# Start-up reordering: expert folding, attention transpose and aggregated-bias rows on the tensor and scalar engines

A Trainium2 kernel in raw Bass, reviewed for correctness before it was run.

## The reference

~~~python
import numpy as np
import jax
import jax.numpy as jnp
def _softmax(x, axis=-1):
    return jax.nn.softmax(x, axis=axis)
def _gelu(x):
    return jax.nn.gelu(x, approximate=True)
def _silu(x):
    return jax.nn.silu(x)
def _sigmoid(x):
    return jax.nn.sigmoid(x)
def _layernorm(x, axis=-1, eps=1e-05):
    m = jnp.mean(x, axis=axis, keepdims=True)
    v = jnp.var(x, axis=axis, keepdims=True)
    return (x - m) / jnp.sqrt(v + eps)
def _scatter_add(tgt, idx, src, axis=0):
    return tgt.at[idx].add(src)
def _segment_sum(src, seg, n):
    return jax.ops.segment_sum(src, seg, n)
kernel_name = 'mk_adaln_ffn_d1_seqx_r8_42eab4'
def setup_inputs(seed: int=0):
    np.random.seed(seed)
    _w = jnp.asarray
    def _rec_inputs():
        import jax
        import jax.numpy as jnp
        _rk = jax.random.key(seed)
        x = -0.000125 + 0.9999 * jax.random.normal(jax.random.fold_in(_rk, 1), (64, 32, 512), jnp.float32)
        _lenS = 32 - jax.random.randint(jax.random.fold_in(_rk, 7), (64,), 0, max(1, 32 // 4) + 1, jnp.int32)
        _lenS2 = 32 - jax.random.randint(jax.random.fold_in(_rk, 8), (64,), 0, max(1, 32 // 4) + 1, jnp.int32)
        cond_128 = 0.0061147 + 1.02565 * jax.random.normal(jax.random.fold_in(_rk, 11), (64, 128), jnp.float32)
        return (x, cond_128)
    x, cond_128 = _rec_inputs()
    def _L0_cond_setup():
        import jax, jax.numpy as jnp
        import numpy as np
        K = 8
        T = 1.0
        D_EMBD = 128
        IN_C = 32
        OUT_C = 32
        BS = 32
        H = 512
        HID = 128
        key = jax.random.key(seed)
        ks = jax.random.split(key, 10)
        s = lambda fan_in: 1.0 / np.sqrt(fan_in)
        return {'x': jax.random.normal(ks[0], (BS, IN_C, H), dtype=jnp.float32), 'embedding': jax.random.normal(ks[1], (BS, D_EMBD), dtype=jnp.float32), 'W0': jax.random.normal(ks[2], (D_EMBD, HID), dtype=jnp.float32) * s(D_EMBD), 'b0': jnp.zeros((HID,), dtype=jnp.float32), 'W1': jax.random.normal(ks[3], (HID, HID), dtype=jnp.float32) * s(HID), 'b1': jnp.zeros((HID,), dtype=jnp.float32), 'W2': jax.random.normal(ks[4], (HID, K), dtype=jnp.float32) * s(HID), 'b2': jnp.zeros((K,), dtype=jnp.float32), 'weight': jax.random.normal(ks[5], (K, OUT_C, IN_C, 1), dtype=jnp.float32) * s(IN_C), 'bias_k': jax.random.normal(ks[6], (K, OUT_C), dtype=jnp.float32) * 0.1}
    _L0_cond_all = _L0_cond_setup()
    _L0_cond_in = {k: v for k, v in _L0_cond_all.items() if k in ('W0', 'b0', 'W1', 'b1', 'W2', 'b2', 'weight', 'bias_k')}
    del _L0_cond_all
    def _L0_ffn_setup():
        import jax, jax.numpy as jnp
        import numpy as np
        HID, INT, LAT, NE, K = (512, 1024, 256, 8, 2)
        LN_EPS = 1e-05
        def _layernorm(x, gamma, beta):
            mu = jnp.mean(x, axis=-1, keepdims=True)
            var = jnp.var(x, axis=-1, keepdims=True)
            return (x - mu) * jax.lax.rsqrt(var + LN_EPS) * gamma + beta
        key = jax.random.key(seed)
        ks = jax.random.split(key, 8)
        s = lambda d: 1.0 / np.sqrt(d)
        return {'hidden_states': jax.random.normal(ks[0], (4, 256, HID), jnp.float32), 'gate_w': jax.random.normal(ks[1], (HID, NE), jnp.float32) * s(HID), 'up_w': jax.random.normal(ks[2], (HID, INT), jnp.float32) * s(HID), 'down_w': jax.random.normal(ks[3], (INT, HID), jnp.float32) * s(INT), 'fc1_w': jax.random.normal(ks[4], (HID, LAT), jnp.float32) * s(HID), 'fc2_w': jax.random.normal(ks[5], (LAT, HID), jnp.float32) * s(LAT), 'expert_w': jax.random.normal(ks[6], (LAT, LAT), jnp.float32), 'ln_gamma': jnp.ones((HID,), jnp.float32), 'ln_beta': jnp.zeros((HID,), jnp.float32)}
    _L0_ffn_all = _L0_ffn_setup()
    _L0_ffn_in = {k: v for k, v in _L0_ffn_all.items() if k in ('gate_w', 'up_w', 'down_w', 'fc1_w', 'fc2_w', 'expert_w', 'ln_gamma', 'ln_beta')}
    del _L0_ffn_all
    return {'x': x, 'cond_128': cond_128, 'L0_cond_W0': _L0_cond_in['W0'], 'L0_cond_b0': _L0_cond_in['b0'], 'L0_cond_W1': _L0_cond_in['W1'], 'L0_cond_b1': _L0_cond_in['b1'], 'L0_cond_W2': _L0_cond_in['W2'], 'L0_cond_b2': _L0_cond_in['b2'], 'L0_cond_weight': _L0_cond_in['weight'], 'L0_cond_bias_k': _L0_cond_in['bias_k'], 'L0_ffn_gate_w': _L0_ffn_in['gate_w'], 'L0_ffn_up_w': _L0_ffn_in['up_w'], 'L0_ffn_down_w': _L0_ffn_in['down_w'], 'L0_ffn_fc1_w': _L0_ffn_in['fc1_w'], 'L0_ffn_fc2_w': _L0_ffn_in['fc2_w'], 'L0_ffn_expert_w': _L0_ffn_in['expert_w'], 'L0_ffn_ln_gamma': _L0_ffn_in['ln_gamma'], 'L0_ffn_ln_beta': _L0_ffn_in['ln_beta']}
def reference(x, cond_128, L0_cond_W0, L0_cond_b0, L0_cond_W1, L0_cond_b1, L0_cond_W2, L0_cond_b2, L0_cond_weight, L0_cond_bias_k, L0_ffn_gate_w, L0_ffn_up_w, L0_ffn_down_w, L0_ffn_fc1_w, L0_ffn_fc2_w, L0_ffn_expert_w, L0_ffn_ln_gamma, L0_ffn_ln_beta):
    import jax
    import jax.numpy as jnp
    def _L0_cond_ref(x, embedding, W0, b0, W1, b1, W2, b2, weight, bias_k):
        import jax, jax.numpy as jnp
        import numpy as np
        K = 8
        T = 1.0
        D_EMBD = 128
        IN_C = 32
        OUT_C = 32
        BS = 32
        H = 512
        HID = 128
        h = jax.nn.gelu(embedding @ W0 + b0, approximate=False)
        h = jax.nn.gelu(h @ W1 + b1, approximate=False)
        att = jax.nn.softmax((h @ W2 + b2) / T, axis=-1)
        agg_w = jnp.einsum('bk,koi->boi', att, weight[..., 0])
        agg_b = att @ bias_k
        out = jnp.einsum('boi,bih->boh', agg_w, x) + agg_b[:, :, None]
        return out
    def _L0_ffn_ref(hidden_states, gate_w, up_w, down_w, fc1_w, fc2_w, expert_w, ln_gamma, ln_beta):
        import jax, jax.numpy as jnp
        import numpy as np
        HID, INT, LAT, NE, K = (512, 1024, 256, 8, 2)
        LN_EPS = 1e-05
        def _layernorm(x, gamma, beta):
            mu = jnp.mean(x, axis=-1, keepdims=True)
            var = jnp.var(x, axis=-1, keepdims=True)
            return (x - mu) * jax.lax.rsqrt(var + LN_EPS) * gamma + beta
        logits = jnp.einsum('bsh,he->bse', hidden_states, gate_w)
        routing_weights, selected_experts = jax.lax.top_k(logits, K)
        h = jax.nn.relu(jnp.einsum('bsh,hi->bsi', hidden_states, up_w)) ** 2
        shared_out = jnp.einsum('bsi,ih->bsh', h, down_w)
        x_latent = jnp.einsum('bsh,hl->bsl', hidden_states, fc1_w)
        expert_out = jnp.einsum('bsl,lm->bsm', x_latent, expert_w)
        moe_out = expert_out * jnp.sum(routing_weights, axis=-1, keepdims=True)
        routed_out = jnp.einsum('bsl,lh->bsh', moe_out, fc2_w)
        return _layernorm(shared_out + routed_out, ln_gamma, ln_beta)
    x = x + _L0_ffn_ref(_L0_cond_ref(x, cond_128, L0_cond_W0, L0_cond_b0, L0_cond_W1, L0_cond_b1, L0_cond_W2, L0_cond_b2, L0_cond_weight, L0_cond_bias_k), L0_ffn_gate_w, L0_ffn_up_w, L0_ffn_down_w, L0_ffn_fc1_w, L0_ffn_fc2_w, L0_ffn_expert_w, L0_ffn_ln_gamma, L0_ffn_ln_beta)
    return x
_drawn_inputs = setup_inputs
def setup_inputs(seed=0):
    import zlib
    import numpy as np
    out = dict(_drawn_inputs(seed))
    spreads = {'L0_cond_b0': (0.0, 0.1),
     'L0_cond_b1': (0.0, 0.1),
     'L0_cond_b2': (0.0, 0.1),
     'L0_ffn_ln_gamma': (1.0, 0.2),
     'L0_ffn_ln_beta': (0.0, 0.1)}
    factors = {}
    for name, (base, spread) in spreads.items():
        noise = np.random.default_rng([zlib.crc32(name.encode()), seed]).standard_normal(out[name].shape)
        drawn = base * np.exp(spread * noise) if base else spread * noise
        out[name] = jnp.asarray(drawn.astype(out[name].dtype))
    for name, factor in factors.items():
        out[name] = (out[name] * factor).astype(out[name].dtype)
    return out
~~~

## The kernel before

This version passed the check below.

Parts that the change does not touch are left out, as marked.

~~~python
import concourse.bass as bass
from concourse import mybir
from contextlib import ExitStack
def adaln_ffn_kernel(
    nc: bass.Bass,
    x: bass.AP,
    mlp: bass.AP,
    kernels: bass.AP,
    latents: bass.AP,
    experts: bass.AP,
    up_w: bass.AP,
    down_w: bass.AP,
    affine: bass.AP,
    out: bass.AP,
):
    fp32 = mybir.dt.float32
    f32r = mybir.dt.float32r
    ALU = mybir.AluOpType
    ACT = mybir.ActivationFunctionType
    AX = mybir.AxisListType
    NB, C, HID = x.shape
    D = mlp.shape[0]
    K = mlp.shape[1] - NB - 2 * D - 2
    LO, K2 = slice(0, K), 2 * K
    ONE_BITS = 0x3F800000
    INT = up_w.shape[1]
    LAT = experts.shape[0]
    NE = latents.shape[1] - LAT
    P = 128
    G = P // C
    NT = NB // G
    TB = 4
    TOK = TB * P
    NBLK = NT // TB
    HC, IC, LC = HID // P, INT // P, LAT // P
    FIRST, REST = slice(0, LAT + HID // 2), slice(LAT + HID // 2, LAT + HID)
    EPS = 1e-5
    WB = 4
    UP_COLS = [(0, 1), (1, 1), (2, 2), (4, 2), (6, 2)]
    DNC = IC // 4
    UP_BANK = [m % WB for m in range(IC)]
    LAT_BANK = [0, 1]
    GATE_BANK = 2
    MIX_BANK = [3, 5, 7, 0]
# ... lines 45 to 52 left out
    aggb_dram = nc.dram_tensor("aggb_dram", (NB * C,), fp32).ap()
    ctx = ExitStack()
    with ctx:
        def sb(name, shape, dt=fp32):
            return ctx.enter_context(nc.sbuf_tensor(name, shape, dt))
        def sem(name):
            return ctx.enter_context(nc.semaphore(name))
# ... lines 60 to 64 left out
        fc1_lo = sb("fc1_lo", [P, HC, LAT], f32r)
        q_hi = sb("q_hi", [P, LC, HID], f32r)
        q_lo = sb("q_lo", [P, LC, HID], f32r)
        h_hi = sb("h_hi", [P, HC, TOK], f32r)
        h_lo = sb("h_lo", [P, HC, TOK], f32r)
        sq_hi = sb("sq_hi", [P, IC, TOK], f32r)
        sq_lo = sb("sq_lo", [P, IC, TOK], f32r)
        lat_hi = sb("lat_hi", [P, LC, TOK], f32r)
        lat_lo = sb("lat_lo", [P, LC, TOK], f32r)
        x_cur = sb("x_cur", [P, TB, HID])
        h_full = sb("h_full", [P, 2, TOK])
# ... lines 76 to 97 left out
        gate_raw = latents_sb[:, :, LAT:LAT + NE]
        experts_sb = sb("experts_sb", [P, LC, LAT + HID])
        expert_T = experts_sb[:, :, 0:LAT]
        fc2_raw = experts_sb[:, :, LAT:LAT + HID]
# ... lines 102 to 111 left out
        bias_sb = sb("bias_sb", [K2, C + K])
        bias_raw = bias_sb[:, 0:C]
        idle = sb("idle", [P, P], f32r)
        sel_g = sb("sel_g", [NB, G])
# ... lines 116 to 122 left out
        att = sb("att", [NB, 2, K])
        att_T = sb("att_T", [K2, NB])
        first_terms = relu_sq[:, :, :].rearrange("p a (t o k) -> p (a t) o k", o=C, k=K)
        next_terms = y_buf[:, :, :].rearrange("p a (t o k) -> p (a t) o k", o=C, k=K)
# ... lines 127 to 131 left out
        att_bias = y_buf[0:K2, 0, 0:TOK]
        aggb_rows = sb("aggb_rows", [NB, C])
        h_sum = [h_full[:, 0, :], h_full[:, 1, :], experts_sb[:, 0, 0:TOK], experts_sb[:, 1, 0:TOK]]
        gate_rows = sb("gate_rows", [P, TB, C])
# ... lines 136 to 141 left out
        ps = ctx.enter_context(nc.psum_tensor("ps", [P, 8, TOK], fp32))
        H1 = ps[:, 4, 0:2 * NB].rearrange("p (a b) -> p a b", a=2)
        H2 = ps[:, 4, 2 * NB:4 * NB].rearrange("p (a b) -> p a b", a=2)
        LOGIT = ps[0:NB, 2, 0:K]
        ATT_T = ps[0:K2, 4, 256:256 + NB]
        ATT_P = ps[:, 1, 0:NT * K].rearrange("p (t k) -> p t k", k=K)
        IDLE = ps[:, 0, 0:2 * P].rearrange("p (a n) -> p a n", a=2)
        GATE = ps[:, GATE_BANK, 0:P].rearrange("p (t r) -> p t r", t=TB)
        FIRST_BIAS = ps[:, 1, :]
        AGGB_ROWS = ps[0:NB, 0, 2 * P:2 * P + C]
        Q = [ps[:, 6, :], ps[:, 7, :]]
        SPREAD = ps[:, 3, 0:P]
        LAST = slice((TB - 1) * P, TB * P)
# ... lines 155 to 162 left out
        weight_loaded = sem("weight_loaded")
        bias_loaded = sem("bias_loaded")
        experts_loaded = [sem(f"experts_loaded{i}") for i in range(LC + 1)]
        x_loaded = sem("x_loaded")
        first_x_loaded = sem("first_x_loaded")
# ... lines 168 to 184 left out
        attT_done = sem("attT_done")
        attT_copied = sem("attT_copied")
        sel_g_ready = sem("sel_g_ready")
        sel_ready = sem("sel_ready")
# ... lines 189 to 203 left out
        attb_lo_ready = sem("attb_lo_ready")
        rows_done = sem("rows_done")
        rows_copied = sem("rows_copied")
        rows_stored = sem("rows_stored")
        aggb_loaded = sem("aggb_loaded")
# ... lines 209 to 259 left out
        def _(sp):
            sp.dma_start(mlp_sb[:, 0:NB + D], mlp[:, 0:NB + D]).then_inc(mlp_loaded[0], 16)
            sp.dma_start(mlp_sb[:, NB + D:], mlp[:, NB + D:]).then_inc(mlp_loaded[1], 16)
            for m in range(LC):
                sp.dma_start(experts_sb[:, m, FIRST], experts_v[:, m, FIRST]).then_inc(experts_loaded[m], 16)
            sp.dma_start(experts_sb[:, :, REST], experts_v[:, :, REST]).then_inc(experts_loaded[LC], 16)
            sp.dma_start(x_cur[:, 0:2, :], x_v[:, 0:2, :]).then_inc(first_x_loaded, 16)
            sp.dma_start(x_cur[:, 2:TB, :], x_v[:, 2:TB, :]).then_inc(x_loaded, 16)
# ... lines 268 to 270 left out
            sp.dma_start(latents_sb[:, :, :], latents_v).then_inc(latents_loaded, 16)
            sp.wait_ge(rows_copied, 1)
            sp.dma_start(aggb_dram.rearrange("(b o) -> b o", o=C), aggb_rows[:, :]).then_inc(rows_stored, 16)
            sp.dma_start(affine_sb[:, :, :], affine.partition_broadcast(P)).then_inc(affine_loaded, 16)
            sp.wait_ge(rows_stored, 16)
# ... lines 276 to 303 left out
        def _(pool):
# ... lines 305 to 311 left out
            nc.gpsimd.tensor_copy(weight_T[:, :, :], weight_t.rearrange("p (k o) -> p o k", o=C)
                                  ).then_inc(weightT_copied, 1)
            pool.wait_ge(bias_loaded, 16)
            pool.wait_ge(attT_copied, 1)
            for part in (0, 1):
                cols = slice(part * TOK // 2, (part + 1) * TOK // 2)
                seqs = slice(part * TOK // C // 2, (part + 1) * TOK // C // 2)
                nc.gpsimd.tensor_tensor(
                    att_bias[:, cols].rearrange("k (b o) -> k b o", o=C),
                    att_T[:, seqs].unsqueeze(2).to_broadcast([K2, TOK // C // 2, C]),
                    bias_raw.unsqueeze(1).to_broadcast([K2, TOK // C // 2, C]),
                    ALU.mult).then_inc(attb_ready, 1)
            pool.wait_ge(attb_ready, 2)
            for part in (0, 1):
                cols = slice(part * TOK // 2, (part + 1) * TOK // 2)
                pool.wait_ge(attb_hi_ready[part], 1)
                nc.gpsimd.tensor_tensor(bias_parts[LO, cols], att_bias[LO, cols], bias_parts[LO, cols].bitcast(fp32),
                                        ALU.subtract).then_inc(attb_lo_ready, 1)
            second = slice(P, 2 * P)
            pool.wait_ge(up_hi_ready, 2)
            nc.gpsimd.tensor_tensor(up_lo[:, :, second], up_raw[:, :, second], up_hi[:, :, second].bitcast(fp32),
                                    ALU.subtract).then_inc(up_lo1_ready, 1)
            def next_mix(b):
                pool.wait_ge(mix_done, HC * (b + 1))
                pool.wait_ge(xbeta_ready, b + 1)
                pool.wait_ge(next_agg_ready, b + 1)
                nc.gpsimd.tensor_tensor(mix[:, :, :].rearrange("p t (g o) -> p t g o", g=G),
                                        agg[:, bass.ds((b + 1) * TB, TB), :].unsqueeze(2).to_broadcast([P, TB, G, C]),
                                        own_seq[:, :].unsqueeze(1).unsqueeze(3).to_broadcast([P, TB, G, C]),
                                        ALU.mult).then_inc(mix_ready, 1)
            def x_plus_beta(b):
                pool.wait_ge(x_loaded, 16 * (b + 1))
                pool.wait_ge(final_done, TB * b)
                nc.gpsimd.tensor_tensor(x_beta, x_cur[:, :, :],
                                        beta_b.unsqueeze(1).to_broadcast([P, TB, HID]),
                                        ALU.add).then_inc(xbeta_ready, 1)
            def inverse_deviations(b):
                for t in range(TB):
                    pool.wait_ge(mv_done, 2 * (TB * b + t + 1))
                    nc.gpsimd.tensor_tensor(rstd[:, :], mv[:, 1:2], half[:, :], ALU.pow).then_inc(rstd_done, 1)
            pool.wait_ge(affine_loaded, 16)
            pool.wait_ge(own_seq_ready, 1)
            next_mix(0)
            pool.wait_ge(mix_ready, 1)
            inverse_deviations(0)
            with pool.Fori(1, NBLK - 1) as b:
                x_plus_beta(b)
                next_mix(b)
                pool.wait_ge(mix_ready, b + 1)
                inverse_deviations(b)
            x_plus_beta(NBLK - 1)
            inverse_deviations(NBLK - 1)
        @block.scalar
        def _(act):
            act.dma_start(weight_raw[:, :, :], weight_v).then_inc(weight_loaded, 16)
            act.dma_start(bias_sb[:, :], kernels[0:K2, C * C:]).then_inc(bias_loaded, 16)
            act.wait_ge(dve_const, 2)
            nc.scalar.activation(warm[:, :], warm[:, :], ACT.Gelu).then_inc(warmed, 1)
            act.wait_ge(mlp_loaded[1], 16)
            act.wait_ge(h1_done, 1)
            nc.scalar.activation(hid1[:, :], H1[:, 0, :], ACT.Gelu, bias=b0_sb).then_inc(gelu_done, 1)
            act.wait_ge(h2_done, 1)
            nc.scalar.activation(hid2[:, :], H2[:, 0, :], ACT.Gelu, bias=b1_sb).then_inc(gelu_done, 1)
            act.wait_ge(warmed, 1)
            nc.scalar.activation(warm[:, :], warm[:, :], ACT.Exp).then_inc(warmed, 1)
            act.wait_ge(logit_done, 1)
            act.wait_ge(max_done, 1)
            nc.scalar.activation(att_exp[:, :], LOGIT, ACT.Exp, bias=neg_max[:, :],
                                 accum_out=exp_sum[:, :]).then_inc(exp_done, 1)
            act.wait_ge(inv_done, 1)
            nc.scalar.mul(att[:, :, :], att_exp[:, :].unsqueeze(1).to_broadcast([NB, 2, K]),
                          exp_inv[:, 0:1]).then_inc(att_done, 1)
            act.wait_ge(attT_done, 1)
            nc.scalar.copy(att_T[:, :], ATT_T).then_inc(attT_copied, 1)
            def split_up(i):
                m, n = UP_COLS[i]
                cols = slice(m * P, (m + n) * P)
                act.wait_ge(up_loaded[i], 16)
                nc.scalar.copy(up_hi[:, :, cols], up_raw[:, :, cols]).then_inc(up_hi_ready, n)
            def q_high(lc):
                act.wait_ge(q_done, lc + 1)
                nc.scalar.copy(q_hi[:, lc, :], Q[lc]).then_inc(q_hi_ready, 1)
            def mix_high(b):
                for c in range(HC):
                    act.wait_ge(h_ready, HC * (b - 1) + c + 1)
                    nc.scalar.copy(h_hi[:, c, :], h_sum[c]).then_inc(h_hi_ready, 1)
            def first_mix_high(c):
                act.wait_ge(h_kept, c + 1)
                nc.scalar.copy(h_hi[:, c, :], h_sum[c]).then_inc(h_hi_ready, 1)
            def bias_high(part):
                cols = slice(part * TOK // 2, (part + 1) * TOK // 2)
                act.wait_ge(attb_ready, part + 1)
                nc.scalar.copy(bias_parts[:, cols], att_bias[:, cols]).then_inc(attb_hi_ready[part], 1)
            act.wait_ge(const_ready, 3)
            bias_high(0)
            bias_high(1)
            act.wait_ge(rows_done, 1)
            nc.scalar.copy(aggb_rows[:, :], AGGB_ROWS).then_inc(rows_copied, 1)
            act.wait_ge(first_terms_ready, 2)
            nc.scalar.copy(att_P[:, :, :], ATT_P).then_inc(attP_copied, 1)
            split_up(0)
            act.wait_ge(bias_spread, 1)
            nc.scalar.copy(agg_b[:, 0:TOK], FIRST_BIAS).then_inc(bias_copied, 1)
            split_up(1)
            first_mix_high(0)
            first_mix_high(1)
            split_up(2)
            first_mix_high(2)
            first_mix_high(3)
            for i in range(3, len(UP_COLS)):
                split_up(i)
            act.wait_ge(latents_loaded, 16)
            nc.scalar.copy(fc1_hi[:, :, :], fc1_raw).then_inc(fc1_hi_ready, 1)
            def relu_square(b, m):
                act.wait_ge(up_done, IC * b + m + 1)
                wait_past(act, sq_lo_ready, IC * b + max(m - 1, 0))
                nc.scalar.activation(relu_sq[:, m % 2, :], ps[:, UP_BANK[m], :], ACT.Relu).then_inc(relu_done, 1)
                act.wait_ge(relu_done, IC * b + m + 1)
                nc.scalar.activation(relu_sq[:, m % 2, :], relu_sq[:, m % 2, :], ACT.Square).then_inc(square_done, 1)
            def latent_gate(b):
                for lc in range(LC):
                    act.wait_ge(lat_done, LC * b + lc + 1)
                    nc.scalar.copy(lat_hi[:, lc, :], ps[:, LAT_BANK[lc], :]).then_inc(lat_hi_ready, 1)
                act.wait_ge(gate_done, G * (b + 1))
                nc.scalar.copy(gate_rows[:, :, :], GATE).then_inc(gate_copied, 1)
            def scale_routed(b, tiles=TB):
                act.wait_ge(top2_done, b + 1)
                for t in range(tiles):
                    act.wait_ge(routed_done, TB * b + t + 1)
                    wait_past(act, final_done, TB * b + max(t - 1, 0))
                    nc.scalar.mul(y_buf[:, t % 2, :], routed(t), top2[:, t:t + 1]).then_inc(scaled_done, 1)
            def down_high(i):
                ks = slice(i * DNC, (i + 1) * DNC)
                act.wait_ge(down_loaded[i], 16)
                nc.scalar.copy(down_hi[:, ks, :], down_raw[:, ks, :]).then_inc(down_hi_ready, 1)
            for m in range(IC):
                relu_square(0, m)
                if m == 3:
                    down_high(0)
                    down_high(1)
                if m in (4, 5):
                    down_high(m - 2)
                if m in (6, 7):
                    q_high(m - 6)
            latent_gate(0)
            mix_high(1)
            scale_routed(0)
            with act.Fori(1, NBLK - 1) as b:
                for m in range(IC):
                    relu_square(b, m)
                latent_gate(b)
                mix_high(b + 1)
                scale_routed(b)
            for m in range(IC):
                relu_square(NBLK - 1, m)
            latent_gate(NBLK - 1)
            act.wait_ge(gate_turned, NBLK)
            act.wait_ge(spread_done, 1)
            nc.scalar.copy(spread_sb, SPREAD).then_inc(spread_copied, 1)
            for lc in range(LC):
                act.wait_ge(lat_scaled_ready, lc + 1)
                nc.scalar.copy(lat_hi[:, lc, LAST], lat_scaled[:, lc, :]).then_inc(last_hi_ready, 1)
            scale_routed(NBLK - 1, TB - 1)
        @block.vector
        def _(dve):
            nc.vector.memset(idle[:, :].bitcast(mybir.dt.uint32), ONE_BITS).then_inc(dve_const, 1)
            nc.vector.memset(warm[:, :], 0.0).then_inc(dve_const, 1)
            nc.vector.memset(ones[:, :].bitcast(mybir.dt.uint32), ONE_BITS).then_inc(dve_const, 1)
            dve.wait_ge(const_ready, 1)
            nc.vector.tensor_reduce(sel_g[:, :], ident[0:NB, 0:NB].rearrange("b (t g) -> b g t", g=G), AX.X,
                                    ALU.add).then_inc(sel_g_ready, 1)
            nc.vector.tensor_reduce(in_tile[:, :], ident[0:NB, 0:NB].rearrange("b (t g) -> b t g", g=G), AX.X,
                                    ALU.add).then_inc(sel_g_ready, 1)
            nc.vector.tensor_reduce(own_seq[:, :], ident[:, :].rearrange("p (g o) -> p g o", g=G), AX.X,
                                    ALU.add).then_inc(own_seq_ready, 1)
            dve.wait_ge(sel_g_ready, 1)
            nc.vector.tensor_copy(sel[0:NB, :, :], sel_g[:, :].unsqueeze(2).to_broadcast([NB, G, C])).then_inc(sel_ready, 1)
            nc.vector.memset(sel[NB:P, :, :], 0.0).then_inc(padded, 1)
            nc.vector.memset(att_tiles[NB:P, :, :], 0.0).then_inc(padded, 1)
            dve.wait_ge(weight_loaded, 16)
            for g in range(G):
                nc.vector.transpose(weight_t[g * C:(g + 1) * C, :],
                                    weight_raw[:, :, :].rearrange("o k i -> o (k i)")).then_inc(weight_t_ready, 1)
            dve.wait_ge(logit_done, 1)
            nc.vector.tensor_reduce(neg_max[:, :], LOGIT, AX.X, ALU.max, negate=True).then_inc(max_done, 1)
            dve.wait_ge(exp_done, 1)
            nc.vector.reciprocal(exp_inv[:, :], exp_sum[:, :]).then_inc(inv_done, 1)
            dve.wait_ge(inv_done, 1)
            dve.wait_ge(sel_g_ready, 2)
            nc.vector.scalar_tensor_tensor(
                out=att_tiles[0:NB, :, :], in0=att_exp[:, :].unsqueeze(1).to_broadcast([NB, NT, K]),
                scalar=exp_inv[:, 0:1], in1=in_tile[:, :].unsqueeze(2).to_broadcast([NB, NT, K]),
                op0=ALU.mult, op1=ALU.mult).then_inc(att_tiles_ready, 1)
            dve.wait_ge(weightT_copied, 1)
# ... lines 506 to 533 left out
            def first_mix_bias(c):
                if c >= 2:
                    dve.wait_ge(q_done, LC)
                dve.wait_ge(mix_done, c + 1)
                nc.vector.tensor_tensor(h_sum[c], ps[:, MIX0_BANK[c], :], agg_b[:, 0:TOK], ALU.add).then_inc(h_kept, 1)
# ... lines 539 to 578 left out
            def latent_low(b):
                for lc in range(LC):
                    dve.wait_ge(lat_hi_ready, LC * b + lc + 1)
                    nc.vector.tensor_tensor(lat_lo[:, lc, :], ps[:, LAT_BANK[lc], :],
                                            lat_hi[:, lc, :].bitcast(fp32), ALU.subtract).then_inc(lat_lo_ready, 1)
# ... lines 584 to 670 left out
            split_square(0, 4)
            down_low(2)
            split_square(0, 5)
            down_low(3)
            split_square(0, 6)
            q_low(0)
            split_square(0, 7)
            q_low(1)
            latent_low(0)
            dve.wait_ge(aggb_loaded, 16)
            mix_bias(1, 0)
            mix_bias(1, 1)
            top_two(0)
            mix_low(1, 0)
            mix_bias(1, 2)
            mix_low(1, 1)
            mix_bias(1, 3)
            mix_low(1, 2)
            mix_low(1, 3)
            for t in range(TB):
                normalise(0, t)
            with dve.Fori(1, NBLK - 1) as b:
                for m in range(IC):
                    split_square(b, m)
                    if m == 3:
                        spread_aggregate(b)
                    if m == 4:
                        sum_aggregate(b)
                latent_low(b)
                mix_bias(b + 1, 0)
                mix_bias(b + 1, 1)
                top_two(b)
                mix_low(b + 1, 0)
                mix_bias(b + 1, 2)
                mix_low(b + 1, 1)
                mix_bias(b + 1, 3)
                mix_low(b + 1, 2)
                mix_low(b + 1, 3)
                for t in range(TB):
                    normalise(b, t)
            for m in range(IC):
                split_square(NBLK - 1, m)
            latent_low(NBLK - 1)
            top_two(NBLK - 1)
            dve.wait_ge(spread_copied, 1)
            for lc in range(LC):
                nc.vector.tensor_tensor(lat_scaled[:, lc, :], ps[:, LAT_BANK[lc], LAST], spread_sb,
                                        ALU.mult).then_inc(lat_scaled_ready, 1)
            for lc in range(LC):
                dve.wait_ge(last_hi_ready, lc + 1)
                nc.vector.tensor_tensor(lat_lo[:, lc, LAST], lat_scaled[:, lc, :], lat_hi[:, lc, LAST].bitcast(fp32),
                                        ALU.subtract).then_inc(last_lo_ready, 1)
            for t in range(TB - 1):
                normalise(NBLK - 1, t)
            normalise_last()
        @block.tensor
        def _(pe):
            def stay_warm(n):
                for i in range(n):
                    nc.tensor.matmul(IDLE, idle[:, :], idle[:, :].unsqueeze(1).to_broadcast([P, 2, P]),
                                     start=True, stop=True)
            def fold_expert(lc, half, m):
                cols = slice(half * HID // 2, (half + 1) * HID // 2)
                return nc.tensor.matmul(Q[lc][:, cols], expert_T[:, m, lc * P:(lc + 1) * P],
                                        fc2_raw[:, m, cols], start=(m == 0), stop=(m == LC - 1))
            pe.wait_ge(dve_const, 1)
            stay_warm(9)
            pe.wait_ge(const_ready, 1)
            pe.wait_ge(mlp_loaded[0], 16)
            nc.tensor.matmul(H1, w0_sb, cond_T.unsqueeze(1).to_broadcast([D, 2, NB]),
                             start=True, stop=True).then_inc(h1_done, 1)
            stay_warm(4)
            pe.wait_ge(dve_const, 3)
            pe.wait_ge(sel_ready, 1)
            pe.wait_ge(padded, 2)
            pe.wait_ge(mlp_loaded[1], 16)
            pe.wait_ge(gelu_done, 1)
            nc.tensor.matmul(H2, w1_sb, hid1[:, :].unsqueeze(1).to_broadcast([D, 2, NB]),
                             start=True, stop=True).then_inc(h2_done, 1)
            pe.wait_ge(experts_loaded[0], 16)
            fold_expert(0, 0, 0)
            pe.wait_ge(gelu_done, 2)
            nc.tensor.matmul(LOGIT, hid2[:, :], w2_sb, start=True, stop=False)
            pe.wait_ge(bias_loaded, 16)
            nc.tensor.matmul(LOGIT, ones[0:K, 0:NB].bitcast(fp32), bias_sb[0:K, C:C + K], start=False, stop=True
                             ).then_inc(logit_done, 1)
            fold_expert(1, 0, 0)
            pe.wait_ge(experts_loaded[1], 16)
            fold_expert(0, 0, 1)
            fold_expert(1, 0, 1)
            pe.wait_ge(att_tiles_ready, 1)
            nc.tensor.matmul(ATT_P.rearrange("p t k -> p (t k)"), sel[:, :, :].rearrange("b g i -> b (g i)"),
                             att_tiles[:, :, :].rearrange("b t k -> b (t k)"),
                             start=True, stop=True).then_inc(attP_done, 1)
            pe.wait_ge(att_done, 1)
            nc.tensor.transpose(ATT_T, att[:, :, :].rearrange("b a k -> b (a k)"),
                                ident[0:NB, 0:NB]).then_inc(attT_done, 1)
            pe.wait_ge(experts_loaded[LC], 16)
            fold_expert(0, 1, 0)
            fold_expert(0, 1, 1).then_inc(q_done, 1)
            fold_expert(1, 1, 0)
            fold_expert(1, 1, 1).then_inc(q_done, 1)
            pe.wait_ge(bias_loaded, 16)
            pe.wait_ge(attT_copied, 1)
            nc.tensor.matmul(AGGB_ROWS, att_T[0:K, :], bias_raw[0:K, :], start=True, stop=True).then_inc(rows_done, 1)
            def mix_chunk(b, c, bank):
                for t in range(TB):
                    last = nc.tensor.matmul(ps[:, bank, t * P:(t + 1) * P],
                                            x_cur[:, t, c * P:(c + 1) * P], mix[:, t, :], start=True, stop=True)
                last.then_inc(mix_done, 1)
            def first_mix_tiles(c, tiles):
                for t in tiles:
                    last = nc.tensor.matmul(ps[:, MIX0_BANK[c], t * P:(t + 1) * P], x_cur[:, t, c * P:(c + 1) * P],
                                            mix[:, t, :], start=True, stop=True)
                return last
            pe.wait_ge(first_x_loaded, 16)
            pe.wait_ge(mix0_ready, 1)
            for c in range(HC - 1):
                first_mix_tiles(c, (0, 1))
            pe.wait_ge(attb_lo_ready, 2)
            pe.wait_ge(attP_copied, 1)
            nc.tensor.matmul(FIRST_BIAS, ones[:, :], bias_rows, start=True, stop=True).then_inc(bias_spread, 1)
            first_mix_tiles(HC - 1, (0, 1))
            pe.wait_ge(x_loaded, 16)
            pe.wait_ge(mix0_ready, 2)
            first_mix_tiles(0, (2, 3)).then_inc(mix_done, 1)
            for c in range(1, HC):
                first_mix_tiles(c, (2, 3)).then_inc(mix_done, 1)
            def three_products(dst, a_hi, a_lo, b_hi, b_lo, first, last):
                nc.tensor.matmul(dst, a_hi, b_hi, start=first, stop=False)
                nc.tensor.matmul(dst, a_hi, b_lo, start=False, stop=False)
                return nc.tensor.matmul(dst, a_lo, b_hi, start=False, stop=last)
            def up_chunk(m, c):
                cols = slice(m * P, (m + 1) * P)
                return three_products(ps[:, UP_BANK[m], :], up_hi[:, c, cols], up_lo[:, c, cols],
                                      h_hi[:, c, :], h_lo[:, c, :], c == 0, c == HC - 1)
            def up_first_block():
                pe.wait_ge(rows_copied, 1)
                pe.wait_ge(bias_copied, 1)
                for c in range(HC):
                    pe.wait_ge(h_hi_ready, c + 1)
                    for m in (0, 1):
                        cols = slice(m * P, (m + 1) * P)
                        pe.wait_ge(up_hi_ready, m + 1)
                        nc.tensor.matmul(ps[:, UP_BANK[m], :], up_hi[:, c, cols], h_hi[:, c, :],
                                         start=(c == 0), stop=False)
                    pe.wait_ge(up_lo_ready, 1)
                    nc.tensor.matmul(ps[:, UP_BANK[0], :], up_lo[:, c, 0:P], h_hi[:, c, :],
                                     start=False, stop=False)
                    pe.wait_ge(up_lo1_ready, 1)
                    nc.tensor.matmul(ps[:, UP_BANK[1], :], up_lo[:, c, P:2 * P], h_hi[:, c, :],
                                     start=False, stop=False)
                    pe.wait_ge(h_lo_ready, c + 1)
                    for m in (0, 1):
                        last = nc.tensor.matmul(ps[:, UP_BANK[m], :], up_hi[:, c, m * P:(m + 1) * P], h_lo[:, c, :],
                                                start=False, stop=(c == HC - 1))
                        if c == HC - 1:
                            last.then_inc(up_done, 1)
                for m in range(2, IC):
                    pe.wait_ge(up_lo_ready, m)
                    if m < WB:
                        pe.wait_ge(h_kept, m - 1)
                    else:
                        pe.wait_ge(relu_done, m - WB + 1)
                    for c in range(HC):
                        last = up_chunk(m, c)
                    last.then_inc(up_done, 1)
            def up_product(b):
                for m in range(IC):
                    if m >= WB:
                        pe.wait_ge(relu_done, IC * b + m - WB + 1)
                    for c in range(HC):
                        if m == 0:
                            pe.wait_ge(h_hi_ready, HC * b + c + 1)
                            pe.wait_ge(h_lo_ready, HC * b + c + 1)
                        last = up_chunk(m, c)
                    last.then_inc(up_done, 1)
            def latent_product(b):
                for lc in range(LC):
                    cols = slice(lc * P, (lc + 1) * P)
                    pe.wait_ge(relu_done, IC * b + WB + lc + 1)
                    for c in range(HC):
                        last = three_products(ps[:, LAT_BANK[lc], :], fc1_hi[:, c, cols], fc1_lo[:, c, cols],
                                              h_hi[:, c, :], h_lo[:, c, :], c == 0, c == HC - 1)
                    last.then_inc(lat_done, 1)
            def gate_product(b):
                pe.wait_ge(relu_done, IC * b + WB + LC + 1)
                pe.wait_ge(h_kept, HC)
                last = [None] * G
                for c in range(HC):
                    tokens = h_sum[c].rearrange("p (t q r) -> p q t r", q=G, r=C)
                    for q in range(G):
                        last[q] = nc.tensor.matmul(ps[q * C:q * C + NE, GATE_BANK, 0:P], gate_raw[:, c, :],
                                                   tokens[:, q, :, :], start=(c == 0), stop=(c == HC - 1),
                                                   tile_position=(0, q * C))
                for q in range(G):
                    last[q].then_inc(gate_done, 1)
            def down_product(b, first_block=False, last_block=False):
                for t in range(TB):
                    rows = slice(t * P, (t + 1) * P)
                    wait_past(pe, y_done, TB * b + max(t - 1, 0))
                    if t == 1 and not last_block:
                        pe.wait_ge(h_ready, HC * b + 3)
                    if last_block and t == TB - 1:
                        pe.wait_ge(last_lo_ready, LC)
                        for half in (0, 1):
                            cols = slice(half * HID // 2, (half + 1) * HID // 2)
                            for lc in range(LC):
                                three_products(last_shared(half), lat_hi[:, lc, rows], lat_lo[:, lc, rows],
                                               q_hi[:, lc, cols], q_lo[:, lc, cols], lc == 0, False)
                            for m in range(IC):
                                last = three_products(last_shared(half), sq_hi[:, m, rows], sq_lo[:, m, rows],
                                                      down_hi[:, m, cols], down_lo[:, m, cols],
                                                      False, m == IC - 1)
                            last.then_inc(shared_done, 1)
                        continue
                    for lc in range(LC):
                        if t == 0:
                            pe.wait_ge(lat_hi_ready, LC * b + lc + 1)
                            pe.wait_ge(lat_lo_ready, LC * b + lc + 1)
                        last = three_products(routed(t), lat_hi[:, lc, rows], lat_lo[:, lc, rows],
                                              q_hi[:, lc, :], q_lo[:, lc, :], lc == 0, lc == LC - 1)
                    last.then_inc(routed_done, 1)
                    for m in range(IC):
# ... lines 895 to 901 left out
                    if last_block and t == 0:
                        pe.wait_ge(top2_done, NBLK)
                        nc.tensor.matmul(SPREAD, top2[:, TB - 1:TB].to_broadcast([P, P]), ident[:, :],
                                         start=True, stop=True).then_inc(spread_done, 1)
            def block_of(b, first_block=False, last_block=False):
                if first_block:
# ... lines 908 to 913 left out
                if not last_block:
# ... lines 915 to 923 left out
                    if first_block:
                        pe.wait_ge(q_lo_ready, LC)
                    mix_chunk(b + 1, 2, MIX_BANK[2])
                    pe.wait_ge(lat_lo_ready, LC * b + 1)
                    mix_chunk(b + 1, 3, MIX_BANK[3])
                down_product(b, first_block, last_block)
            block_of(0, first_block=True)
            with pe.Fori(1, NBLK - 1) as b:
                block_of(b)
            block_of(NBLK - 1, last_block=True)
_OUTS = [((64, 32, 512), 'float32')]
def kernel(x, cond_128, L0_cond_W0, L0_cond_b0, L0_cond_W1, L0_cond_b1, L0_cond_W2, L0_cond_b2, L0_cond_weight,
# ... lines 936 to 963 left out
    for name, value in ins.items():
        v = _np.ascontiguousarray(value)
        arrays[f"in_{name}_dram"] = v
        args.append(nc.dram_tensor(f"in_{name}_dram", v.shape, _mybir.dt.from_np(v.dtype), kind="ExternalInput").ap())
    for i, (shape, dtype) in enumerate(_OUTS):
        dt = _mybir.dt.from_np(_np.dtype(dtype))
        args.append(nc.dram_tensor(f"out_{i}_dram", shape, dt, kind="ExternalOutput").ap())
# ... lines 971 to 975 left out
~~~

## The change

The change shortens the path to the first mix. The small matmul for the aggregated bias rows of the later blocks moves behind the first block's bias matmul, and its evacuation on the scalar engine moves behind the copies that the first block needs. One expert-fold matmul moves ahead of the attention matmuls to fill the time spent waiting for the softmax. The explicit waits for the bias load and the attention transpose are dropped, because the tensor engine has by then waited on later results.

~~~diff
--- before.py
+++ after.py
@@ -404,15 +404,15 @@
                 nc.scalar.copy(bias_parts[:, cols], att_bias[:, cols]).then_inc(attb_hi_ready[part], 1)
             act.wait_ge(const_ready, 3)
             bias_high(0)
             bias_high(1)
-            act.wait_ge(rows_done, 1)
-            nc.scalar.copy(aggb_rows[:, :], AGGB_ROWS).then_inc(rows_copied, 1)
             act.wait_ge(first_terms_ready, 2)
             nc.scalar.copy(att_P[:, :, :], ATT_P).then_inc(attP_copied, 1)
             split_up(0)
             act.wait_ge(bias_spread, 1)
             nc.scalar.copy(agg_b[:, 0:TOK], FIRST_BIAS).then_inc(bias_copied, 1)
+            act.wait_ge(rows_done, 1)
+            nc.scalar.copy(aggb_rows[:, :], AGGB_ROWS).then_inc(rows_copied, 1)
             split_up(1)
             first_mix_high(0)
             first_mix_high(1)
             split_up(2)
@@ -757,23 +757,20 @@
             fold_expert(1, 0, 0)
             pe.wait_ge(experts_loaded[1], 16)
             fold_expert(0, 0, 1)
             fold_expert(1, 0, 1)
+            pe.wait_ge(experts_loaded[LC], 16)
+            fold_expert(0, 1, 0)
             pe.wait_ge(att_tiles_ready, 1)
             nc.tensor.matmul(ATT_P.rearrange("p t k -> p (t k)"), sel[:, :, :].rearrange("b g i -> b (g i)"),
                              att_tiles[:, :, :].rearrange("b t k -> b (t k)"),
                              start=True, stop=True).then_inc(attP_done, 1)
             pe.wait_ge(att_done, 1)
             nc.tensor.transpose(ATT_T, att[:, :, :].rearrange("b a k -> b (a k)"),
                                 ident[0:NB, 0:NB]).then_inc(attT_done, 1)
-            pe.wait_ge(experts_loaded[LC], 16)
-            fold_expert(0, 1, 0)
             fold_expert(0, 1, 1).then_inc(q_done, 1)
             fold_expert(1, 1, 0)
             fold_expert(1, 1, 1).then_inc(q_done, 1)
-            pe.wait_ge(bias_loaded, 16)
-            pe.wait_ge(attT_copied, 1)
-            nc.tensor.matmul(AGGB_ROWS, att_T[0:K, :], bias_raw[0:K, :], start=True, stop=True).then_inc(rows_done, 1)
             def mix_chunk(b, c, bank):
                 for t in range(TB):
                     last = nc.tensor.matmul(ps[:, bank, t * P:(t + 1) * P],
                                             x_cur[:, t, c * P:(c + 1) * P], mix[:, t, :], start=True, stop=True)
@@ -789,8 +786,9 @@
                 first_mix_tiles(c, (0, 1))
             pe.wait_ge(attb_lo_ready, 2)
             pe.wait_ge(attP_copied, 1)
             nc.tensor.matmul(FIRST_BIAS, ones[:, :], bias_rows, start=True, stop=True).then_inc(bias_spread, 1)
+            nc.tensor.matmul(AGGB_ROWS, att_T[0:K, :], bias_raw[0:K, :], start=True, stop=True).then_inc(rows_done, 1)
             first_mix_tiles(HC - 1, (0, 1))
             pe.wait_ge(x_loaded, 16)
             pe.wait_ge(mix0_ready, 2)
             first_mix_tiles(0, (2, 3)).then_inc(mix_done, 1)
~~~

## The check

The check is the build for the chip, then a run in the instruction-level simulator with its race detector on. The run must end, and the outputs must be finite and agree with the reference within bounds. The ways it can end:

A. it passes
B. a data race: two accesses to the same memory (SBUF, PSUM or DRAM) that nothing orders, a PSUM bank conflict among them
C. a semaphore race: a wait that different increments can meet, or an increment or clear that is not ordered with a wait and can change what the wait sees
D. deadlock or hang: instructions wait on each other for ever, whether the build finds the cycle, the simulator stops, or the run times out
E. NaN or inf turns up in an output or on the way
F. wrong values: finite, but they differ from the reference by more than the check allows
G. a read of memory that was never written or still holds another tile's data, or an access out of bounds
H. the build refuses the kernel: no space, an operand or instruction that the hardware rules do not allow, or a check of the builder such as low-precision accumulation
I. the chip stops the program with an error

## The review, before the run

Sizes: NB=64, C=32, K=8, G=4, NT=16, TB=4, TOK=512, HC=4, LC=2. Each `ps[:, i, :]` is one 2 KiB bank.

**Moved fold, bank 6.** `fold_expert(0, 1, 0)` opens columns 256:512 of `Q[0]` with start. Both matmuls of columns 0:256 are already issued, so clearing the bank's written bits harms no open sum. The next PE writes go to banks 1 and 4. Then `fold_expert(0, 1, 1)` accumulates in bank 6 with no other start in between. Its REST columns are covered by `pe.wait_ge(experts_loaded[LC], 16)`, and that load is queued on SP behind no wait. Safe.

**Operands of AGGB_ROWS.**
- `bias_raw`: PE waited `bias_loaded` before the second LOGIT matmul.
- `att_T`: Pool waits `attT_copied` before its multiplies, and its `attb_lo_ready` increments follow. PE waits `attb_lo_ready` at 2 before the matmul.
- Both buffers are separate allocations and are not reused in the code shown. Safe.

**Bank 0.** IDLE and AGGB_ROWS are both PE writes in order. ACT reads after `rows_done`. The next writer, `up_first_block`, waits `rows_copied`. Safe.

**Bank 1.** ACT copies ATT_P, PE waits `attP_copied`, FIRST_BIAS is written, ACT waits `bias_spread`, and PE waits `bias_copied` before the up product. Safe.

**Liveness.** ACT now waits `rows_done` after `bias_spread`. PE issues AGGB_ROWS directly after FIRST_BIAS with no wait between, so there is no cycle there. SP holds at `sp.wait_ge(rows_copied, 1)`, which now also needs `split_up(0)`. The up loads must therefore be issued before that wait. The three omitted lines ahead of the latents load fit that loop. DVE needs `aggb_loaded` only late in block 0.

**Counts.** `rows_done`, `rows_copied`, `bias_spread` and `attT_copied` each still get one increment against a threshold of 1. `q_done` still reaches 2. No loop body changes.

**Numerics.** The matmul operands, dtypes and accumulation orders are the same.

**The removed `pe.wait_ge(attT_copied, 1)`.** Besides the operand, this wait ordered the ACT read of ATT_T, `nc.scalar.copy(att_T[:, :], ATT_T)`, before later PE writes into bank 4. ATT_T is `ps[0:K2, 4, 256:256 + NB]`.

The first mix needs four banks. The waits `h_kept, m - 1` for m=2 and m=3 place chunks 0 and 1 in banks 2 and 3. Banks 0 and 1 hold AGGB_ROWS and FIRST_BIAS, and banks 6 and 7 hold Q. Chunks 2 and 3 therefore take banks 4 and 5, most naturally `MIX0_BANK` = [2, 3, 4, 5], although that line is not shown.

The loop `for c in range(HC - 1): first_mix_tiles(c, (0, 1))` now runs behind only `first_x_loaded` and `mix0_ready` at 1. The visible Pool and ACT code never increments `mix0_ready`, so DVE must. The natural DVE chain is `attP_done`, product, reduction, own-sequence multiply, and PE issues ATT_P before the transpose. Nothing visible leads from the ACT copy to `mix0_ready`.

PE would then write bank 4, columns 0:256, in all four quadrants, with no ordering against an ACT read of columns 256:320 in quadrant 0. The bytes are disjoint. The Trainium skill's PSUM page says different engines on one bank and quadrant collide even at disjoint columns. Tiles 2 and 3, of which tile 2 does overlap ATT_T's bytes, come after `attb_lo_ready` and are ordered.

In time, the copy should finish well before `mix0_ready`. The result then depends on whether the detector judges bank use by ordering or by real overlap. The kernel respects bank ordering even for two readers: ACT waits `first_terms_ready` at 2 before reading ATT_P, which suggests ordering matters. If bank 4 belongs to chunk 3, the `attb_lo_ready` wait closes the hazard.

The place that deserves the least trust is the first bank-4 mix write against the ATT_T copy.

A 0.44, B 0.48, C 0.01, D 0.03, E 0.005, F 0.02, G 0.005, H 0.005, I 0.005

Forecast: B

## The result

The version failed with a data race.

~~~text
PsumBankConflict: PSUM bank conflict (core 0): PE WRITE(ps) and the earlier Activation READ(ps) both use PSUM bank 4, partitions 0-31, and nothing orders them: the earlier instruction is Activation instruction #9 and engine PE is only synchronized with Activation instructions through #8. Two engines may not access one 2048-byte PSUM bank within the same 32-partition quadrant at the same time, reads included and whether or not their bytes overlap (here partitions 0-15 on Activation and 0-127 on PE): the bank is one single-ported RAM per partition and the hardware does not arbitrate. On trn2 the NEFF runs to completion and NRT reports TRAINIUM_NC_ERROR_TYPE_PSUM_COLLISION (NRT_EXEC_COMPLETED_WITH_ERR, code 1004), a colliding read can return corrupted data and a colliding Activation or DVE write is mostly dropped; measured for every pairing of a PE write, an Activation read or write and a DVE read or write in one block, clean across quadrants and across banks. Order the two with a semaphore wait, or put them on different banks. (neuron-cc's scheduler fences such pairs, in a pass concourse does not run; Tile serializes the accesses to each PSUM bank.)
Prior Instruction I-263 : ACT TensorCopy wait:S[attT_done]>=1 out=[dt.float32@att_T_set:[[64, 16], [1, 64]]] in=[dt.float32@ps_set+2304:[[4096, 16], [1, 64]]]  update:S[attT_copied]++1
Current Instruction I-1148 :  PE Matmult out=[dt.float32@ps_set+2048:[[4096, 128], [1, 128]]] in=[dt.float32@mix_set:[[512, 128], [1, 128]], dt.float32@x_cur_set+256:[[2048, 128], [1, 128]]] start_tensor_calc=True stop_tensor_calc=True tile_size=(128, 128) tile_position=(0, 0) 
~~~

## The repair

A later version passed the same check. Against the failing version:

~~~diff
--- before.py
+++ after.py
@@ -774,18 +774,19 @@
                 for t in range(TB):
                     last = nc.tensor.matmul(ps[:, bank, t * P:(t + 1) * P],
                                             x_cur[:, t, c * P:(c + 1) * P], mix[:, t, :], start=True, stop=True)
                 last.then_inc(mix_done, 1)
             def first_mix_tiles(c, tiles):
                 for t in tiles:
                     last = nc.tensor.matmul(ps[:, MIX0_BANK[c], t * P:(t + 1) * P], x_cur[:, t, c * P:(c + 1) * P],
                                             mix[:, t, :], start=True, stop=True)
                 return last
+            pe.wait_ge(attT_copied, 1)
             pe.wait_ge(first_x_loaded, 16)
             pe.wait_ge(mix0_ready, 1)
             for c in range(HC - 1):
                 first_mix_tiles(c, (0, 1))
             pe.wait_ge(attb_lo_ready, 2)
             pe.wait_ge(attP_copied, 1)
             nc.tensor.matmul(FIRST_BIAS, ones[:, :], bias_rows, start=True, stop=True).then_inc(bias_spread, 1)
             nc.tensor.matmul(AGGB_ROWS, att_T[0:K, :], bias_raw[0:K, :], start=True, stop=True).then_inc(rows_done, 1)
             first_mix_tiles(HC - 1, (0, 1))
~~~

## Why

**The fault.** The change removed three lines from the tensor engine's stream after the expert folds. They are `pe.wait_ge(bias_loaded, 16)`, `pe.wait_ge(attT_copied, 1)` and the AGGB_ROWS matmul, and only the matmul was put back, behind FIRST_BIAS. The `attT_copied` wait had done two jobs:

- It made `att_T` valid as the operand of AGGB_ROWS.
- It ordered the scalar engine's read of ATT_T in bank 4 before every later PE write into that bank.

The first job is still covered at the matmul's new place. PE waits `attb_lo_ready` at 2 there, and Pool raises that only after its own `pool.wait_ge(attT_copied, 1)`. The second job is not covered. The mix loop `for c in range(HC - 1)` runs before the `attb_lo_ready` wait.

**How the message arises.** ATT_T is `ps[0:K2, 4, 256:256 + NB]`. With 512 columns per bank, its first element is 4 × 512 + 256 = 2304, which is the tool's `ps_set+2304`, on K2 = 16 partitions.

The PE instruction writes `ps_set+2048`. This is bank 4, columns 0:128, which is tile t = 0. Its other operand starts at `x_cur_set+256`. In `x_cur[:, t, c * P:(c + 1) * P]` with t = 0, an offset of 256 means c = 2. The writer is therefore the first tile of chunk 2, and `MIX0_BANK[2]` is 4.

The tool says PE is synchronised with the scalar engine through instruction #8, and the copy is #9. If the two DMA starts are counted, the printed scalar stream has the `att` multiply as eighth and the ATT_T copy as ninth. PE's last knowledge would then come from `pe.wait_ge(att_done, 1)`. The three folds after the transpose wait on nothing, and `first_x_loaded` and `mix0_ready` bring no news of the copy. The increments of `mix0_ready` are in lines left out, but the tool's statement settles that the one PE has waited for here is not ordered behind the copy.

The bytes are disjoint, columns 0:128 against 256:320. The conflict is over the bank in the first 32-partition quadrant. Tile t = 2 does overlap ATT_T's columns, but it comes after the `attb_lo_ready` wait.

**The repair.** Its one new line, `pe.wait_ge(attT_copied, 1)`, stands directly before the mix waits. The scalar engine raises `attT_copied` when the copy completes, so every mix write into bank 4 follows the read. This is a cure, because it adds the missing order on the semaphore attached to the read itself. It cannot close a cycle: the copy's own wait is for `attT_done`, PE issues the transpose that raises it earlier in its own stream, and the scalar instruction before the copy raises `att_done`, which PE has already waited for.

The rest of the change stays as it was. The moved fold, the later AGGB_ROWS matmul and its later evacuation are all still in the version that passed, so none of them was a fault that the check sees. The `bias_loaded` wait was not restored either, and PE already holds that wait before the second LOGIT matmul.

**Not settled.** Chunks 0 and 1 use other banks, so the wait could probably stand just before chunk 2 and stall PE less (not run). No run shows how close in time the copy and the write came.

## On a chip

It could do harm: the Trainium skill's PSUM page says a PE write and a scalar-engine read on one bank and quadrant raise a collision error even at disjoint columns, that the run ends with status 1004, and that the read mostly gets wrong data; the tool message agrees, saying that a colliding read can return corrupted data. That needs real overlap in time, and nothing shown says whether the copy would still be running when chunk 2 starts, so a chip run might often come out clean (not run).

## The review in hindsight

The review was right, and named the pair that the tool reported: the ATT_T copy and the first bank-4 mix write. The step that decided it was to ask what else `pe.wait_ge(attT_copied, 1)` had ordered besides the operand of AGGB_ROWS. From the banks already in use it then placed chunk 2 in bank 4, and it saw that the `attb_lo_ready` wait comes too late for tiles 0 and 1. The tool's offsets confirm the placement.

Two steps were weaker. "The visible Pool and ACT code never increments `mix0_ready`, so DVE must" is not proved by the print, since part of Pool's code is left out; those lines stand ahead of Pool's `weight_T` copy, so DVE remains the likely source, and the conclusion that nothing led from the copy to the first increment of that semaphore held. And it gave a pass 0.44, in part because "the copy should finish well before `mix0_ready`". An unordered pair is what a race detector looks for, so likely timing deserved less weight.

## What to carry to other kernels

When a wait is dropped or moved along with the instruction it stood before, list everything the wait ordered, not only that instruction's operands: it may also have fenced a read of a PSUM bank that a later instruction writes into. After such a move, take each PSUM bank and check that the engine's next access to it is still ordered after the last access, read or write, by another engine. Judge this by bank and 32-partition quadrant, since disjoint columns do not make it safe.
